# A change to a kernel

A Trainium2 kernel in raw Bass. Each change is traced through the code before it is run; then its result is given, and at the end why.

## The inputs

From the reference program:

~~~python
kernel_name = 'mk_cond_resid_d4_seqx_r4_20ee24'
~~~

The reference program's inputs, by name, type and shape:

~~~text
x: float32 [4, 512, 512]
cond_2048: float32 [4, 512]
L0_cond_W_emb: float32 [512, 1024]
L0_cond_b_emb: float32 [1024]
L0_cond_g_norm: float32 [512]
L0_cond_W_qkv: float32 [512, 1536]
L0_cond_g_q: float32 [32]
L0_cond_g_k: float32 [32]
L0_cond_W_out: float32 [512, 512]
L1_cond_W_ih: float32 [512, 1536]
L1_cond_W_hh: float32 [512, 1536]
L1_cond_b_ih: float32 [1536]
L1_cond_b_hh: float32 [1536]
L3_cond_b: float32 [512]
~~~

## The kernel

This version passes the check below. Parts that the changes do not touch are left out, as marked.

~~~python
import math
import concourse.bass as bass
from concourse import mybir
from contextlib import ExitStack
F32 = mybir.dt.float32
BF16 = mybir.dt.bfloat16
ALU = mybir.AluOpType
ACT = mybir.ActivationFunctionType
AX = mybir.AxisListType
B, T, D, HEADS = 4, 512, 512, 16
P = 128
C = D // P
NG = 4
DH = D // HEADS
TAPS = B
PAD = TAPS - 1
TP = T + PAD
TB = T // P
# ... lines 19 to 26 stand in the diff
        def sem(name):
# ... lines 28 to 34 stand in the diff
        arena = sb("arena", [P, 36608])
        def at(first, n):
            return arena[:, first:first + n]
        used = [0]
        def take(n):
            used[0] += n
            return at(used[0] - n, n)
        w_all = take(C * 3 * D)
        wqk = w_all[:, 0:8 * D].rearrange("p (c s k n) -> p c s k n", c=C, s=2, k=C)
        wv = w_all[:, 8 * D:12 * D].rearrange("p (k n) -> p k n", k=C)
# ... lines 45 to 55 left out
        NPT = 3
# ... lines 57 to 65 left out
        ident_h = sb("ident_h", [P, P], BF16)
        top = sb("top", [P, 2, TB * NG])
        top_h = sb("top_h", [P, TB, P], BF16)
        mT = sb("mT", [P, T], BF16)
        modT = sb("modT", [P, 2, C, B])
        sT = sb("sT", [P, 2, C, 32])
        gqs = sb("gqs", [P, 1])
        eps = sb("eps", [P, 1])
        tap = sb("tap", [P, TAPS, NI])
# ... lines 75 to 81 stand in the diff
        l_x = [sem(f"l_x{b}") for b in range(1, B)]
        l_qk = [sem(f"l_qk{c}") for c in range(C)]
        d_const, g_const = sem("d_const"), sem("g_const")
        p_emb, d_turn, d_mod, d_wout = sem("p_emb"), sem("d_turn"), sem("d_mod"), sem("d_wout")
        a_xsq, g_xsq, p_xs, a_rx = sem("a_xsq"), sem("g_xsq"), sem("p_xs"), sem("a_rx")
        d_xn, g_xn = sem("d_xn"), sem("g_xn")
        p_proj, a_raw, a_sq = [[sem(f"{n}_{s}") for s in "qk"] for n in ("p_proj", "a_raw", "a_sq")]
# ... lines 89 to 91 left out
        d_hi = sem("d_hi")
        p_st, a_exp, p_pv, g_acc = sem("p_st"), sem("a_exp"), sem("p_pv"), sem("g_acc")
        p_sum, a_lsum, a_rsum, d_o = sem("p_sum"), sem("a_lsum"), sem("a_rsum"), sem("d_o")
        wrz = at(0, 8 * D).rearrange("p (k n) -> p k n", k=C)
        wn = at(8 * D, 4 * D).rearrange("p (k n) -> p k n", k=C)
        n_early = at(8192, C * 3 * P).rearrange("p (c b t) -> p c b t", c=C, b=3)
        gi_n = at(9728, NI * (T + 1)).rearrange("p (i t) -> p i t", i=NI)
# ... lines 99 to 105 stand in the diff
        g_unit, g_take, g_last, g_n = sem("g_unit"), sem("g_take"), sem("g_last"), sem("g_n")
        g_store = [sem(f"g_store{b}") for b in range(B)]
        s_ring = [sem("s_ring0"), sem("s_ring1")]
        s_first = sem("s_first")
        UNIT = (("n", 0), ("n", 1), (0, 0), (0, 1), ("n", 2), (1, 0), (1, 1), ("n", 3), (2, 0), (2, 1))
        FINAL, LAST_N = (PQ, PK, 0, 1), (SS, OB, PQ, PK)
        def broadcast(v):
            return v.rearrange("(a n) -> a n", a=1).broadcast_to([P, v.shape[0]])
        def gate_of(c):
            return gi_n.rearrange("p (h b c) t -> p h c b t", h=2, c=2)[:, c // 2, c % 2]
# ... lines 116 to 122 stand in the diff
        used[0] = 33840
        def tile(shape):
            v = take(math.prod(shape[1:]))
            if len(shape) == 2:
                return v
            if len(shape) == 3:
# ... lines 129 to 155 stand in the diff
        def has_out(n):
            return n >= 4 and n % 4 < 2
        def v_of(n, i):
            return n // 4 + 1, 2 * (n % 2) + i
        def out_of(n, i):
# ... lines 161 to 166 stand in the diff
            @block.sync
            def _(e):
                for c in range(0, 2):
                    e.dma_start(seq_cb[:, c, 0, PAD:TP], x[:, c, 0, :]).then_inc(l_x0[c], 16)
                e.dma_start(vecT[:].rearrange("p c r -> p (c r)"), vec).then_inc(l_vec, 16)
                e.wait_ge(l_emb[1], 16)
                for c in range(2):
                    e.dma_start(wqk[:, c].rearrange("p s k n -> p (s k n)"), w_qk[:, c, :]).then_inc(l_qk[c], 16)
                e.dma_start(wv.rearrange("p k n -> p (k n)"), w_v).then_inc(l_v, 16)
                for c in range(2, C):
                    e.dma_start(wqk[:, c].rearrange("p s k n -> p (s k n)"), w_qk[:, c, :]).then_inc(l_qk[c], 16)
                e.dma_start(seq_cb[:, :, 1, PAD:TP], x[:, :, 1, :]).then_inc(l_x[0], 16)
# ... lines 179 to 185 stand in the diff
                    e.wait_ge(p_proj[s], NS)
                e.dma_start(w_all[:, 0:8 * D], w_rz).then_inc(s_wih, 16)
                for s in range(2):
                    e.wait_ge(d_n[s], NS)
                e.dma_start(bias_rz, broadcast(b_rz[0:2 * D])).then_inc(g_bias, 16)
                e.dma_start(bias_hh, broadcast(b_rz[2 * D:4 * D])).then_inc(g_bias, 16)
                for b in range(B - 1):
                    e.wait_ge(g_take, UNIT.index((b, 1)) + 1)
# ... lines 194 to 208 stand in the diff
            def _(e):
                def wait(sem_, n):
                    e.wait_ge(sem_, n)
                    e.sem_inc(s_apart, 1)
                def add_shift(b):
                    for c in range(C):
                        wait(d_xn, C * b + c + 1)
# ... lines 216 to 222 left out
                def add_third(n):
                    wait(g_acc, 3 * n + 1)
                    wait(a_exp, 8 * n + 6)
                    e.tensor_tensor(acc, acc, pT[:, (4 * n + 2) % NPT], ALU.add).then_inc(g_acc, 1)
                def add_last(n):
                    wait(g_acc, 3 * n + 2)
                    wait(a_exp, 8 * n + 8)
                    e.tensor_tensor(acc, acc, pT[:, (4 * n + 3) % NPT], ALU.add).then_inc(g_acc, 1)
                def add_squares(b):
                    wait(a_xsq, C * b + C)
# ... lines 233 to 239 stand in the diff
                e.memset(seq[:, :, 0:PAD], 0.0).then_inc(g_const, 1)
                for n in range(NS):
                    add_first(n)
                    if has_x(n):
                        add_shift(n // 4 + 1)
                    add_third(n)
                    if n and has_x(n + 1):
# ... lines 247 to 252 stand in the diff
                    if b:
                        e.wait_ge(l_x[b - 1], 16)
                        e.wait_ge(p_xs, x_products(b - 1))
                    for c in range(C):
                        if b == 0:
                            e.wait_ge(l_x0[c], 16)
                        e.activation(xsq[:, c], seq_cb[:, c, b, PAD:TP], ACT.Square).then_inc(a_xsq, 1)
# ... lines 260 to 365 left out
            def _(e):
# ... lines 367 to 409 left out
                def take(u):
                    e.wait_ge(g_unit, u + 1)
                    b, q = UNIT[u]
                    if b == "n":
                        e.tensor_copy(n_early[:, q].rearrange("p b t -> p (b t)"), bank[PQ + u % 2][:, 0:3 * P]
                                      ).then_inc(g_take, 1)
                    else:
                        if b == 2 and q == 0:
                            e.wait_ge(g_store[0], P // 32 * 16)
                        part = slice(D * q, D * q + D)
                        e.tensor_tensor(stg[b][:, part], bank[PQ + u % 2], bias_rz[:, part], ALU.add).then_inc(g_take, 1)
# ... lines 421 to 504 left out
                e.memset(ring.rearrange("p s n -> p (s n)"), 0.0).then_inc(g_clear, 1)
                for c in range(C):
                    e.wait_ge(p_out, C * (B - 1) + c + 1)
# ... lines 508 to 522 stand in the diff
                    e.wait_ge(g_last, q + 1)
                    e.tensor_tensor(stg[B - 1][:, part], bank[2 + q], bias_rz[:, part], ALU.add).then_inc(g_take, 1)
            @block.tensor
            def _(e):
                def product(dst, w, v, start, stop):
                    for g in range(NG):
                        rows = slice(32 * g, 32 * g + 32)
                        last = e.matmul(dst[rows], w[:, rows], v, start=start, stop=stop)
# ... lines 531 to 543 left out
                def project(s, n, chunks):
                    b, c = divmod(n, C)
                    for k in chunks:
# ... lines 547 to 557 left out
                        last = product(bank[PQ + s], wqk[:, c, s, k], xnT[:, k], k == 0, k == C - 1)
# ... lines 559 to 584 left out
                def value_tile(n, i, chunks):
                    b, t = v_of(n, i)
                    for k in chunks:
# ... lines 588 to 596 left out
                        last = product(bank[PQ + i], xnT[:, k, P * t:P * t + P], wv[:, k], k == 0, k == C - 1)
                        if k == C - 1:
                            last.then_inc(p_v, 1)
                def out_tile(n, i, chunks):
                    b, c = out_of(n, i)
                    for k in chunks:
# ... lines 603 to 611 left out
                        last = product(bank[PQ + i], wout[:, k, P * c:P * c + P], oT[:, b % 2, k], k == 0, k == C - 1)
# ... lines 613 to 619 left out
                def scores(n, j):
# ... lines 621 to 627 left out
                    for g in range(NG):
                        q = slice(32 * g, 32 * g + 32)
                        last = e.matmul(bank[g], qT[q, n % 3, P * j:P * j + P], kT[q, n % 3], start=True, stop=True)
                    last.then_inc(p_s, 1)
                def gates(first, last):
                    rows = slice(PAD, PAD + P)
# ... lines 634 to 662 left out
                def gates_last():
                    rows = slice(PAD, PAD + P)
# ... lines 665 to 675 left out
                def turn_tops(n):
# ... lines 677 to 681 left out
                    for t in range(TB):
                        last = product(bank[SS][:, P * t:P * t + P], top_h[:, t], ident_h[:], True, True)
                    last.then_inc(p_top, 1)
                def shifted(n, j):
# ... lines 686 to 694 left out
                    for g in range(NG):
                        q = slice(32 * g, 32 * g + 32)
                        last = e.matmul(bank[g], ones_h[q, :], mT[q, :], start=False, stop=True)
                        if g % 2:
                            last.then_inc(p_st, 1)
                def weigh(n, j):
# ... lines 701 to 708 left out
                    for g in range(NG):
                        h = slice(P * c + 32 * g, P * c + 32 * g + 32)
                        last = e.matmul(bank[OB][32 * g:32 * g + 32], v_nat[:, b % 2, j, h], pT[:, i % NPT, g],
                                        start=j == 0, stop=j == TB - 1)
                    last.then_inc(p_pv, 1)
                def sums(n):
# ... lines 715 to 719 left out
                    for i, src in enumerate(terms):
                        for g in range(NG):
                            last = e.matmul(bank[SS][32 * g:32 * g + 32], ones[:, 0:32], src[:, g], start=i == 0,
# ... lines 723 to 734 left out
                for k in range(C):
                    e.wait_ge(l_emb[k], 16)
                    for G in range(NG):
                        last = e.matmul(bank[PQ][32 * G:32 * G + B, 0:256], vecT[:, k, 0:B], wemb[:, k, :, G, :],
# ... lines 739 to 800 left out
                for j in range(4):
# ... lines 802 to 805 left out
                    if j < 3:
                        gates(19 + 5 * j - (j == 0), 21 + 5 * j)
                gates(34, C * len(UNIT))
# ... lines 809 to 811 left out
                for c in (2, 3, 0, 1):
                    out_last(c, range(C - 1))
# ... lines 814 to 834 stand in the diff
        ended = at(6144, 6 * wide)
        def conv_part(i, held=prd):
            return held[:, wide * i:wide * i + wide].rearrange("p (i s) -> p i s", s=NB)
        def along(v):
            return v.rearrange("p (i s) -> p i s", s=1).broadcast_to([P, NI, NB])
        def conv_product(e, src, k, t, held=prd):
            return e.tensor_tensor(conv_part(k, held), along(tap[:, k]), src[:, :, bass.ds(t + k, NB)], ALU.mult)
        def conv_add(e, dst, a, b, held=prd):
# ... lines 843 to 845 left out
        def store(e, first, n, item, items):
# ... lines 847 to 851 left out
            e.dma_start(out[:, item:item + items, first:first + n], seq[:, item:item + items, first:first + n]).then_inc(s_store, 16)
        with nc.Block() as block:
            @block.sync
            def _(e):
                def bring_rz(q, v):
                    if q >= NRZ:
# ... lines 858 to 876 stand in the diff
                    skip = RZ_AT[-2] + AW - first if first == RZ_AT[-1] else 0
                    rows = gi_d[g].rearrange("b t j n -> (b t) (j n)")
                    e.dma_start(rows[:, first + skip:first + AW], blk[:, q % 2, skip:AW]).then_inc(s_kept[q % 2], 16)
                def next_half(first):
                    if first % 32 == 0 and first >= P:
                        done = len(RZ_AT) * (first // 32 - P // 32 + 1)
# ... lines 883 to 886 left out
                for i in range(2):
                    e.sem_inc(s_kept[i], 16)
                for v in range(2):
                    bring_rz(0, v)
                bring_n(0)
                for q in range(P // 32):
# ... lines 893 to 900 stand in the diff
                        if q + 1 < BODIES:
                            for v in range(2):
                                e.wait_ge(st["s_rzpart"], 2 * q + v + 1)
                                bring_rz(q + 1, v)
                            e.wait_ge(st["s_npart"], q + 1)
# ... lines 906 to 908 left out
                    if step > P and step % P in (16, 20, 24, 28):
                        store(e, *stores[4 * (step // P - 1) + (step % P - 16) // 4])
                e.wait_ge(st["s_seed_z"], 2 * T)
                e.sem_inc(s_ring[0], 16 * NG)
                for s in stores[4 * (TB - 1):]:
                    store(e, *s)
# ... lines 915 to 959 stand in the diff
                    if q >= NRZ:
                        e.sem_inc(st["s_ataken"], 1)
                        return
                    first = RZ_BLOCKS[q][1]
                    e.wait_ge(s_kept[q % 2], 16 * (1 + q // 2))
                    e.tensor_tensor(blk[:, q % 2], bank[FA][:, 0:AW], bias_rz[:, first:first + AW], ALU.add
                                    ).then_inc(st["s_ataken"], 1)
                def seed_n(r):
# ... lines 968 to 994 stand in the diff
                for src in (seq, seq2):
                    n = 0 if src is seq else 7
# ... lines 997 to 1003 left out
                    if src is seq:
                        e.tensor_tensor(seq2[:, :, t + PAD:T + PAD], conv_part(4, ended), conv_part(5, ended), ALU.add).then_inc(done, 1)
                        e.wait_ge(done, n + 7)
                    else:
                        conv_add(e, 4, 4, 5, ended).then_inc(done, 1)
                        e.wait_ge(done, n + 7)
                        e.tensor_tensor(seq[:, :, t:T], conv_part(4, ended), along(b3x[:]), ALU.add).then_inc(done, 1)
# ... lines 1011 to 1030 stand in the diff
                    for v in range(RING):
                        u = v % 2
# ... lines 1033 to 1140 stand in the diff
            @block.gpsimd
            def _(e):
                e.wait_ge(st["s_clear"], N_CLEAR)
                s = st["s_pool"]
                def wait(sem_, n):
                    e.wait_ge(sem_, n)
                    e.sem_inc(s_apart, 1)
# ... lines 1148 to 1195 left out
_INS = ['x', 'cond_2048', 'L0_cond_W_emb', 'L0_cond_b_emb', 'L0_cond_g_norm', 'L0_cond_W_qkv', 'L0_cond_g_q',
        'L0_cond_g_k', 'L0_cond_W_out', 'L1_cond_W_ih', 'L1_cond_W_hh', 'L1_cond_b_ih', 'L1_cond_b_hh', 'L3_cond_b']
def kernel(**inputs):
# ... lines 1199 to 1201 left out
    x, cond, W_emb, b_emb, g_norm, W_qkv, g_q, g_k, W_out, W_ih, W_hh, b_ih, b_hh, b3 = [np.asarray(inputs[n]) for n in _INS]
    def rows(w):
        return w.reshape(C, P, -1).transpose(1, 0, 2)
    def by_group(w):
        return w.reshape(-1, w.shape[-1] // D, C, NG, DH).transpose(0, 1, 3, 2, 4).reshape(w.shape)
# ... lines 1207 to 1210 left out
    def by_head(g):
        return np.broadcast_to(np.tile(g, NG)[:, None], (P, C))
    columns = [by_feature(cond[b]) for b in range(B)] + [by_feature(g_norm), by_feature(b3)]
# ... lines 1214 to 1216 left out
    laid = {
        "x": x.transpose(2, 0, 1).reshape(C, P, B, T).transpose(1, 0, 2, 3),
        "vec": np.stack(columns, axis=2).reshape(P, C * NR),
        "w_emb": rows(by_group(W_emb)).reshape(P, -1),
        "w_qk": qk.reshape(P, C, -1),
        "w_v": rows(W_qkv[:, 2 * D:3 * D]).reshape(P, -1),
# ... lines 1223 to 1229 stand in the diff
    nc = bacc.Bacc("TRN2", target_bir_lowering=False, num_devices=1)
    arrays, args = {}, []
    for name, a in laid.items():
        a = np.ascontiguousarray(a)
        arrays[f"in_{name}"] = a
        args.append(nc.dram_tensor(f"in_{name}", a.shape, mybir.dt.from_np(a.dtype), kind="ExternalInput").ap())
    args.append(nc.dram_tensor("out_0", (P, NI, T), F32, kind="ExternalOutput").ap())
    build(nc, *args)
    r = run_bass_kernel_spmd(nc, [arrays], core_ids=[0])
    return r.results[0]["out_0"].reshape(P, C, B, T).transpose(2, 3, 1, 0).reshape(B, T, D)
~~~

## The check

Each version is built for the chip and then run in the instruction-level simulator with its race detector on. The run must end, and the outputs must be finite and agree with the reference within bounds. A version can fail by a data race, a semaphore race, a deadlock, NaN or inf, wrong values, a read of memory that it has not written, or a refusal by the build. The simulator fills memory that was never written with NaN and refuses most reads of bytes that still belong to an earlier tile.

## Change 1, to the kernel above

~~~diff
--- before.py
+++ after.py
@@ -19,8 +19,9 @@
 NI = C * B
 EPS = 1e-6
 NS = C * B
+PARTS = 3
 R_COND, R_GN, R_B3, R_BES, R_BEH, R_BN, R_GQ, R_GK, NR = 0, 4, 5, 6, 7, 8, 9, 10, 11
-def build(nc, x, vec, w_emb, w_qk, w_v, w_out, w_rz, w_n, w_hh, b_rz, out):
+def build(nc, x, vec, w_emb, w_qk, w_v, w_out, w_rz, w_n, w_hh, w_hn, b_rz, out):
     with ExitStack() as ctx:
         def sb(name, shape, dt=F32):
             return ctx.enter_context(nc.sbuf_tensor(name, shape, dt))
@@ -28,7 +29,10 @@
             return ctx.enter_context(nc.semaphore(name))
         ps = ctx.enter_context(nc.psum_tensor("ps", [P, 8 * 512], F32))
         bank = [ps[:, 512 * i:512 * i + 512] for i in range(8)]
-        whh = sb("whh", [P, C, 3 * D])
+        whh = sb("whh", [P, C, 2 * D])
+        whn = sb("whn", [P, D])
+        wn3 = sb("wn3", [P, C, PARTS, D], BF16)
+        bhn = sb("bhn", [P, P])
         seq = sb("seq", [P, NI, TP])
         vecT = sb("vecT", [P, C, NR])
         ident = sb("ident", [P, P])
@@ -75,7 +79,7 @@
         b3x = sb("b3x", [P, NI])
         seq_cb = seq[:].rearrange("p (c b) t -> p c b t", c=C)
         s_apart = sem("s_apart")
-        s_whh, s_wih, s_brz = sem("s_whh"), sem("s_wih"), sem("s_brz")
+        s_whh, s_wih, s_whn, g_whn, s_bhz = sem("s_whh"), sem("s_wih"), sem("s_whn"), sem("g_whn"), sem("s_bhz")
         PQ, PK, SS, OB = 4, 5, 6, 7
         l_vec, l_v, l_out = sem("l_vec"), sem("l_v"), sem("l_out")
         l_emb, l_x0 = [[sem(f"{n}{k}") for k in range(C)] for n in ("l_emb", "l_x0_")]
@@ -99,7 +103,7 @@
         bias_rz = at(18432, 2 * D)
         bias_hh = at(19456, 2 * D)
         stg = (at(20992, 2 * D), at(22016, 2 * D), at(20992, 2 * D), at(6144, 2 * D))
-        SLOT, RING, HALF = 384, 16, 8
+        SLOT, RING, HALF = 2 * P, 16, 8
         ring = at(19456, RING * SLOT).rearrange("p (s n) -> p s n", s=RING)
         gi_d = nc.dram_tensor("gi_d", (T // 32, B, 32, 2 * NG, P), F32).ap()
         s_wn, g_bias, g_sum, g_clear, s_bhn = sem("s_wn"), sem("g_bias"), sem("g_sum"), sem("g_clear"), sem("s_bhn")
@@ -116,7 +120,7 @@
         def load_ring(e, half, first, batches=B):
             slots = slice(HALF * half, HALF * half + HALF)
             for g in range(NG):
-                e.dma_start(ring[32 * g:32 * g + batches, slots, 0:2 * P],
+                e.dma_start(ring[32 * g:32 * g + batches, slots, :],
                             gi_d[first // 32, 0:batches, first % 32:first % 32 + HALF, 2 * g:2 * g + 2, :].rearrange("b t q n -> b t (q n)")
                             ).then_inc(s_ring[half], 16)
         seq2 = at(25600, NI * TP).rearrange("p (i t) -> p i t", i=NI)
@@ -129,27 +133,35 @@
                 return v.rearrange("p (a b) -> p a b", a=shape[1])
             return v.rearrange("p (a b c) -> p a b c", a=shape[1], b=shape[2])
         NH = NI // 2
-        HS = 3 * NH
-        hb = tile([P, 2, 2, HS + 1])
-        trn = tile([P, 2, 2, P])
+        HS, HW = 3 * NH, PARTS + 1
+        NS5 = PARTS + 2
+        h_all = take(4 * (HS + 1) * HW)
+        hb = h_all.rearrange("p (u h s w) -> p u h s w", u=2, h=2, w=HW)
+        h_tops = h_all.bitcast(BF16).rearrange("p (u h s w e) -> p u h s w e", u=2, h=2, w=HW, e=2)
+        trr = tile([P, 2, 64])
         trz = tile([P, 2, 64])
-        r_d0 = tile([P, 2, 2 * NH])
-        pre = tile([P, 2, 2 * NH])
+        trn = tile([P, 2, 2 * NH * NS5])
+        r_d0 = tile([P, 2, NH * NS5])
+        pre = tile([P, 2, NH * NS5])
         z_d0 = tile([P, 2, HS])
         prd = tile([P, 8 * NI * 2 * TAPS])
-        st = {n: sem(n) for n in ("s_clear", "s_open", "s_h", "s_rn", "s_z", "s_tr", "s_sig", "s_pre",
-                                  "s_tanh", "s_seed_rn", "s_seed_z", "s_x3", "s_pool", "s_rzpart", "s_ataken", "s_npart", "s_nfree",
-                                  "s_nseed", "s_npair")}
+        st = {n: sem(n) for n in ("s_clear", "s_h", "s_top", "s_p", "s_r", "s_z", "s_n", "s_tr", "s_tz", "s_tn", "s_sig", "s_pre",
+                                  "s_tanh", "s_seed_r", "s_seed_z", "s_seed_n", "s_x3", "s_pool", "s_rzpart", "s_ataken",
+                                  "s_npart", "s_nfree", "s_nseed", "s_npair")}
         s_kept = [sem("s_kept0"), sem("s_kept1")]
         s_apair = [sem("s_apair0"), sem("s_apair1")]
-        RN, RZ, FA, FN = (0, 1), (2, 3), 4, 5
-        N_CLEAR = 8
-        def h_of(u, h):
-            return hb[:, u, h, 0:HS].rearrange("p (i s) -> p i s", s=3)[:, :, 2]
+        R, Z, N, FA, FN = (0, 1), (2, 3), (6, 7), 4, 5
+        N_CLEAR = 15
+        def h_of(u, h, part=0):
+            return hb[:, u, h, 2:HS:3, part]
+        def top_of(u, h, part):
+            return h_tops[:, u, h, 2:HS:3, part, 1]
+        def rest(e, u, h, part):
+            return e.tensor_tensor(h_of(u, h, part + 1), h_of(u, h, part), top_of(u, h, part), ALU.subtract)
         def first_rows(e, groups):
             e.wait_ge(g_take, len(UNIT) + 2)
             for g in groups:
-                e.dma_start(ring[32 * g + B - 1:32 * g + B, :, 0:2 * P],
+                e.dma_start(ring[32 * g + B - 1:32 * g + B, :, :],
                             stg[B - 1][0:RING, 2 * P * g:2 * P * g + 2 * P]).then_inc(s_first, 16)
         def has_v(n):
             return n < 0 or (n % 4 >= 2 and n // 4 + 1 < B)
@@ -161,6 +173,7 @@
             return n // 4 - 1, 2 * (n % 2) + i
         def has_x(n):
             return n in (1, 5, 9)
+        SPLITS, SPLIT_OPS = (2, 3, 6, 7), 2 * PARTS - 1
         def x_products(b):
             return C * min(b + 1, 2) + max(b - 1, 0)
         with nc.Block() as block:
@@ -179,7 +192,16 @@
                 e.dma_start(wout.rearrange("p k n -> p (k n)"), w_out).then_inc(l_out, 16)
                 for b in range(2, B):
                     e.dma_start(seq_cb[:, :, b, PAD:TP], x[:, :, b, :]).then_inc(l_x[b - 1], 16)
+                for k in range(C):
+                    if k:
+                        e.wait_ge(g_whn, SPLIT_OPS * k)
+                    e.dma_start(whn[:], w_hn[:, D * k:D * k + D]).then_inc(s_whn, 16)
                 e.dma_start(whh[:].rearrange("p k n -> p (k n)"), w_hh).then_inc(s_whh, 16)
+                e.wait_ge(s_bhz, 1)
+                for g in range(NG):
+                    v = b_rz[4 * D + P * g:4 * D + P * g + P]
+                    for b in range(B):
+                        e.dma_start(bhn[32 * g + HW * b:32 * g + HW * b + 1, :], v.rearrange("(a n) -> a n", a=1)).then_inc(s_bhn, 16)
                 e.wait_ge(p_v, TB * B)
                 e.dma_start(w_all[:, 8 * D:12 * D], w_n).then_inc(s_wn, 16)
                 for s in range(2):
@@ -194,15 +216,11 @@
                     for q in range(P // 32):
                         e.dma_start(gi_d[q, b].rearrange("t j n -> t (j n)"), stg[b][32 * q:32 * q + 32]).then_inc(g_store[b], 16)
                 e.wait_ge(g_clear, 1)
-                for g in range(NG):
-                    v = b_rz[4 * D + P * g:4 * D + P * g + P]
-                    e.dma_start(ring[32 * g:32 * g + B, :, 2 * P:SLOT],
-                                v.rearrange("(a s n) -> a s n", a=1, s=1).broadcast_to([B, RING, P])).then_inc(s_bhn, 16)
                 for b in range(B - 1):
                     e.wait_ge(g_store[b], P // 32 * 16)
                 for half in range(2):
                     load_ring(e, half, HALF * half, B - 1)
-                e.wait_ge(s_bhn, NG * 16)
+                e.wait_ge(s_bhn, NG * B * 16)
                 e.wait_ge(s_whh, 16)
                 first_rows(e, (0, 1))
             @block.gpsimd
@@ -233,7 +251,16 @@
                     e.tensor_tensor(xsq[:, 0:2], xsq[:, 0:2], xsq[:, 2:4], ALU.add).then_inc(g_xsq, 1)
                     wait(g_xsq, 2 * b - 3)
                     e.tensor_tensor(xsq[:, 0], xsq[:, 0], xsq[:, 1], ALU.add).then_inc(g_xsq, 1)
+                def split_weights(k):
+                    wait(s_whn, 16 * k + 16)
+                    for i in range(PARTS):
+                        if i:
+                            wait(g_whn, SPLIT_OPS * k + 2 * i - 1)
+                            e.tensor_tensor(whn[:], whn[:], wn3[:, k, i - 1], ALU.subtract).then_inc(g_whn, 1)
+                            wait(g_whn, SPLIT_OPS * k + 2 * i)
+                        e.tensor_copy(wn3[:, k, i], whn[:]).then_inc(g_whn, 1)
                 e.memset(ident[:], 0.0).then_inc(g_const, 1)
+                e.memset(bhn[:], 0.0).then_inc(s_bhz, 1)
                 wait(g_const, 1)
                 e.affine_select(out=ident[:], in_=ident[:], compare_op=ALU.not_equal, fill=1.0, base=0,
                                 pattern=[[-1, P]], channel_multiplier=1).then_inc(g_const, 1)
@@ -247,6 +274,8 @@
                         add_squares((n + 1) // 4 + 1)
                     if n + 1 < NS:
                         add_last(n)
+                    if n in SPLITS:
+                        split_weights(SPLITS.index(n))
             @block.scalar
             def _(e):
                 def squares_x(b):
@@ -508,15 +537,21 @@
                     e.tensor_tensor(seq_cb[:, c, B - 1, PAD:TP], seq_cb[:, c, B - 1, PAD:TP], bank[FINAL[c]], ALU.add
                                     ).then_inc(d_out, 1)
                 c = st["s_clear"]
-                for v in (hb.rearrange("p u h w -> p (u h w)"), r_d0, seq2[:, :, 0:PAD],
-                          trn.rearrange("p h q w -> p (h q w)")):
+                for v in (h_all, r_d0, seq2[:, :, 0:PAD], trn.rearrange("p h w -> p (h w)")):
                     e.memset(v, 0.0).then_inc(c, 1)
                 e.memset(z_d0.rearrange("p h w -> p (h w)"), 0.0).then_inc(c, 1)
                 e.wait_ge(c, 5)
                 e.memset(z_d0.rearrange("p h (i s) -> p (h i) s", s=3)[:, :, 1], -1.0).then_inc(c, 1)
+                e.memset(r_d0.rearrange("p h (i s) -> p (h i) s", s=NS5)[:, :, 1:HW], 1.0).then_inc(c, 1)
                 for h in range(2):
                     e.tensor_copy(h_of(0, h).rearrange("p (b c) -> p b c", b=B),
                                   vecT[:, 2 * h:2 * h + 2, 0:B].rearrange("p c b -> p b c")).then_inc(c, 1)
+                for part in range(PARTS - 1):
+                    e.wait_ge(c, 9 + 2 * part)
+                    for h in range(2):
+                        rest(e, 0, h, part).then_inc(c, 1)
+                e.wait_ge(c, 13)
+                e.sem_inc(c, 2)
                 e.memset(gi_n[:, :, T], 0.0)
                 for q in range(2):
                     part = slice(D * q, D * q + D)
@@ -814,21 +849,23 @@
                 for c in range(C):
                     out_last(c, range(C - 1, C))
                 gates_last()
-        AW, NW = 114, 55
+        AW, NW = 57, 55
         CW = 2 * NW
         RZ_AT = [min(AW * j, 2 * D - AW) for j in range(-(-2 * D // AW))]
         N_AT = [min(a, T - NW) for a in range(P, T, NW)]
         RZ_BLOCKS = [(g, first) for g in range(P // 32, T // 32) for first in RZ_AT]
         N_BLOCKS = [(first, c, b) for first in N_AT for c in range(C) for b in (0, 2)]
-        BODIES = 2 * len(N_BLOCKS)
+        BODIES = C * len(N_BLOCKS)
+        AK = (slice(0, C - 1), slice(C - 1, C))
         NRZ = len(RZ_BLOCKS)
-        assert NRZ <= BODIES and 4 * BODIES <= T
+        assert NRZ <= BODIES and 2 * BODIES <= T
         blk = tile([P, 2, AW])
         used[0] = 7168
         a_fixed = tile([P, C, P])
         a_moving = tile([P, C, AW])
-        n_fixed = tile([P, 2, P])
-        n_moving = tile([P, 2, CW])
+        n_fixed = tile([P, P])
+        n_moving = tile([P, CW])
+        assert used[0] <= 8192, used
         NB, POOL_OPS, END_OPS = 8, 8, 15
         wide = NB * NI
         s_store, s_end = sem("out_store"), sem("s_end")
@@ -858,19 +895,19 @@
                         e.sem_inc(s_apair[v], 32)
                         return
                     g, first = RZ_BLOCKS[q]
-                    ks = slice(2 * v, 2 * v + 2)
+                    ks = AK[v]
                     if first == 0:
                         e.dma_start(a_fixed[:, ks, :].rearrange("p k (b t) -> p (k b) t", b=B),
-                                    seq[:, 2 * B * v:2 * B * v + 2 * B, PAD + 32 * g:PAD + 32 * g + 32]).then_inc(s_apair[v], 16)
+                                    seq[:, B * ks.start:B * ks.stop, PAD + 32 * g:PAD + 32 * g + 32]).then_inc(s_apair[v], 16)
                     else:
                         e.sem_inc(s_apair[v], 16)
                     e.dma_start(a_moving[:, ks, :], wrz[:, ks, first:first + AW]).then_inc(s_apair[v], 16)
                 def bring_n(r):
-                    first, c, b = N_BLOCKS[r // 2]
-                    e.dma_start(n_fixed, wn[:, 2 * (r % 2):2 * (r % 2) + 2, P * c:P * c + P]).then_inc(st["s_npair"], 16)
-                    for i in range(2):
-                        e.dma_start(n_moving[:, i].rearrange("p (b t) -> p b t", b=2),
-                                    seq_cb[:, 2 * (r % 2) + i, b:b + 2, PAD + first:PAD + first + NW]).then_inc(st["s_npair"], 16)
+                    first, c, b = N_BLOCKS[r // C]
+                    k = r % C
+                    e.dma_start(n_fixed, wn[:, k, P * c:P * c + P]).then_inc(st["s_npair"], 16)
+                    e.dma_start(n_moving.rearrange("p (b t) -> p b t", b=2),
+                                seq_cb[:, k, b:b + 2, PAD + first:PAD + first + NW]).then_inc(st["s_npair"], 16)
                 def keep(q):
                     e.wait_ge(st["s_ataken"], q + 2)
                     g, first = RZ_BLOCKS[q]
@@ -893,8 +930,8 @@
                     e.dma_start(gi_d[q, B - 1].rearrange("t j n -> t (j n)"), stg[B - 1][32 * q:32 * q + 32]
                                 ).then_inc(g_store[B - 1], 16)
                 e.wait_ge(g_store[B - 1], P // 32 * 16)
-                for q in range(T // 4):
-                    step = 4 * q
+                for q in range(T // 2):
+                    step = 2 * q
                     if step % HALF == 0 and 0 < step < T - HALF:
                         next_half(step + HALF)
                     if q < BODIES:
@@ -915,45 +952,57 @@
                 e.wait_ge(s_store, 16 * len(stores))
             @block.vector
             def _(e):
-                def step(t, u):
+                def step(t, u, gate_op):
                     def count(v):
                         return v if isinstance(v, int) else e.snap(v)
                     half = (count(2 * t + 1), count(2 * t + 2))
-                    h4 = count(2 * t + 4)
-                    n_at = (count(6 * t + 2), count(6 * t + 5))
+                    h_half = (count(2 * t + 3), count(2 * t + 4))
                     now = count(t + PAD)
-                    def turn_rn(h):
-                        e.wait_ge(st["s_rn"], half[h])
-                        for q in range(2):
-                            e.transpose(trn[:, h, q].rearrange("p (i c s) -> p c i s", c=2, s=2)[:, :, :, 0],
-                                        bank[RN[h]][:, 64 * q:64 * q + 64].rearrange("p (c i) -> p c i", c=2)
-                                        ).then_inc(st["s_tr"], 1)
+                    def turn_r(h):
+                        e.wait_ge(st["s_r"], half[h])
+                        e.transpose(trr[:, h].rearrange("p (i c) -> p c i", c=2),
+                                    bank[R[h]][:, 0:64].rearrange("p (c i) -> p c i", c=2)).then_inc(st["s_tr"], 1)
                     def turn_z(h):
                         e.wait_ge(st["s_z"], half[h])
                         e.transpose(trz[:, h].rearrange("p (i c) -> p c i", c=2),
-                                    bank[RZ[h]][:, 0:64].rearrange("p (c i) -> p c i", c=2)
-                                    ).then_inc(st["s_tr"], 1)
+                                    bank[Z[h]][:, 0:64].rearrange("p (c i) -> p c i", c=2)).then_inc(st["s_tz"], 1)
+                    def turn_n(h):
+                        e.wait_ge(st["s_n"], half[h])
+                        e.transpose(trn[:, h].rearrange("p (b c s) -> p c b s", c=2, s=NS5)[:, :, :, 0:HW],
+                                    bank[N[h]][:, 0:64].rearrange("p (c b s) -> p c b s", c=2, s=HW)).then_inc(st["s_tn"], 1)
                     def scan_n(h):
-                        e.wait_ge(st["s_tr"], n_at[h])
-                        e.wait_ge(st["s_sig"], half[h])
-                        e.tensor_tensor_scan(pre[:, h], r_d0[:, h], trn[:, h, 1, 0:2 * NH], 0.0,
+                        for name in (("s_tn", "s_sig"), ("s_sig", "s_tn"))[h]:
+                            e.wait_ge(st[name], half[h])
+                        e.tensor_tensor_scan(pre[:, h], r_d0[:, h], trn[:, h, 0:NH * NS5], 0.0,
                                              ALU.mult, ALU.add).then_inc(st["s_pre"], 1)
                     def scan_h(h):
                         e.wait_ge(st["s_tanh"], half[h])
-                        e.tensor_tensor_scan(hb[:, 1 - u, h, 0:HS], z_d0[:, h], hb[:, u, h, 1:HS + 1], 0.0,
+                        e.tensor_tensor_scan(hb[:, 1 - u, h, 0:HS, 0], z_d0[:, h], hb[:, u, h, 1:HS + 1, 0], 0.0,
                                              ALU.mult, ALU.add).then_inc(st["s_h"], 1)
-                    turn_rn(0)
+                    def second(h):
+                        e.wait_ge(st["s_h"], h_half[h])
+                        rest(e, 1 - u, h, 0).then_inc(st["s_top"], 1)
+                    def third(h):
+                        e.wait_ge(st["s_top"], half[h])
+                        rest(e, 1 - u, h, 1).then_inc(st["s_p"], 1)
+                    turn_r(0)
                     turn_z(0)
+                    turn_n(0)
                     scan_n(0)
-                    turn_rn(1)
+                    turn_r(1)
+                    turn_n(1)
                     scan_h(0)
                     turn_z(1)
                     scan_n(1)
+                    second(0)
+                    gate_op()
+                    third(0)
                     scan_h(1)
-                    e.wait_ge(st["s_h"], h4)
+                    second(1)
+                    third(1)
                     x_now = seq[:, :, bass.ds(now, 1)].rearrange("p (h c b) t -> p h c (b t)", h=2, c=2)
                     e.tensor_tensor(x_now, x_now,
-                                    hb[:, 1 - u, :, 0:HS].rearrange("p h (b c s) -> p h c b s", c=2, s=3)[:, :, :, :, 2],
+                                    hb[:, 1 - u, :, 2:HS:3, 0].rearrange("p h (b c) -> p h c b", c=2),
                                     ALU.add).then_inc(st["s_x3"], 1)
                 def take_rz(q):
                     e.wait_ge(st["s_rzpart"], 2 * q + 2)
@@ -968,27 +1017,27 @@
                     if r:
                         e.wait_ge(st["s_nfree"], r)
                     c = N_BLOCKS[r][1]
-                    e.tensor_copy(bank[FN][:, 0:CW], vecT[:, c, R_BN:R_BN + 1].broadcast_to([P, CW])).then_inc(st["s_nseed"], 2)
+                    e.tensor_copy(bank[FN][:, 0:CW], vecT[:, c, R_BN:R_BN + 1].broadcast_to([P, CW])).then_inc(st["s_nseed"], C)
                 def take_n(r):
                     first, c, b = N_BLOCKS[r]
-                    e.wait_ge(st["s_npart"], 2 * r + 2)
+                    e.wait_ge(st["s_npart"], C * r + C)
                     e.tensor_copy(gate_of(c)[:, b:b + 2, first:first + NW], bank[FN][:, 0:CW].rearrange("p (b t) -> p b t", b=2)
                                   ).then_inc(st["s_nfree"], 1)
                 e.wait_ge(st["s_clear"], N_CLEAR)
                 e.sem_inc(st["s_h"], 2)
+                e.sem_inc(st["s_p"], 2)
                 e.sem_inc(st["s_ataken"], 1)
                 seed_n(0)
-                for q in range(BODIES):
-                    for v in range(4):
-                        step(4 * q + v, v % 2)
-                        if v == 0 and q and q % 2 == 0:
-                            seed_n(q // 2)
-                        if v == 2:
-                            take_rz(q)
-                        if v == 3 and q % 2 == 1:
-                            take_n(q // 2)
-                for t in range(4 * BODIES, T):
-                    step(t, t % 2)
+                def gate_ops(t):
+                    q, v = divmod(t, 2)
+                    if v == 1 and q < BODIES:
+                        take_rz(q)
+                    if v == 0 and q % C == 0 and 0 < q <= BODIES:
+                        take_n(q // C - 1)
+                        if q < BODIES:
+                            seed_n(q // C)
+                for t in range(T):
+                    step(t, t % 2, lambda: gate_ops(t))
                 t, done = T - NB, s_end
                 e.wait_ge(st["s_pool"], POOL_OPS * (T // NB - 2) + 5)
                 e.wait_ge(st["s_x3"], T)
@@ -1011,20 +1060,21 @@
             @block.scalar
             def _(e):
                 e.wait_ge(st["s_clear"], N_CLEAR)
-                n_in = trn[:, :, 1, 0:2 * NH].rearrange("p h (i s) -> p h i s", s=2)[:, :, :, 1]
+                n_in = trn[:, :, 0:NH * NS5].rearrange("p h (i s) -> p h i s", s=NS5)[:, :, :, HW]
                 def bring(t):
                     e.activation(n_in, gi_n[:, :, bass.ds(t, 1)].rearrange("p (h i) a -> p h (i a)", h=2), ACT.Copy)
-                def seed_rn(h, s):
-                    e.activation(bank[RN[h]][:, 0:P].rearrange("p (q n) -> p q n", q=2),
-                                 at(19456 + SLOT * s + 64 * h, 512).rearrange("p (q w) -> p q w", q=2)[:, :, 0:64], ACT.Copy).then_inc(st["s_seed_rn"], 1)
+                def seed_r(h, s):
+                    e.activation(bank[R[h]][:, 0:64], ring[:, s, 64 * h:64 * h + 64], ACT.Copy).then_inc(st["s_seed_r"], 1)
                 def seed_z(h, s):
-                    e.activation(bank[RZ[h]][:, 0:64], ring[:, s, P + 64 * h:P + 64 * h + 64], ACT.Copy
+                    e.activation(bank[Z[h]][:, 0:64], ring[:, s, P + 64 * h:P + 64 * h + 64], ACT.Copy
                                  ).then_inc(st["s_seed_z"], 1)
+                def seed_n(h):
+                    e.activation(bank[N[h]][:, 0:64], bhn[:, 64 * h:64 * h + 64], ACT.Copy).then_inc(st["s_seed_n"], 1)
                 e.wait_ge(s_ring[0], 16 * NG)
                 e.wait_ge(s_first, 16 * NG)
                 for h in range(2):
-                    seed_rn(h, 0)
-                for h in range(2):
+                    seed_r(h, 0)
+                    seed_n(h)
                     seed_z(h, 0)
                 bring(0)
                 with e.Fori(0, T // RING) as it:
@@ -1033,108 +1083,119 @@
                         t = it * RING + v
                         s = (v + 1) % RING
                         half = (e.snap(2 * t + 1), e.snap(2 * t + 2))
-                        turned = [e.snap(6 * t + i) for i in range(1, 7)]
                         following = e.snap(t + 1)
                         def reset(h):
-                            e.wait_ge(st["s_tr"], turned[3 * h])
-                            e.activation(r_d0[:, h].rearrange("p (i s) -> p i s", s=2)[:, :, 1],
-                                         trn[:, h, 0, 0:2 * NH].rearrange("p (i s) -> p i s", s=2)[:, :, 0],
+                            e.wait_ge(st["s_tr"], half[h])
+                            e.activation(r_d0[:, h].rearrange("p (i s) -> p i s", s=NS5)[:, :, HW], trr[:, h, 0:NH],
                                          ACT.Sigmoid).then_inc(st["s_sig"], 1)
                         def update(h):
-                            e.wait_ge(st["s_tr"], turned[3 * h + 2])
+                            e.wait_ge(st["s_tz"], half[h])
                             e.activation(z_d0[:, h].rearrange("p (i s) -> p i s", s=3)[:, :, 2], trz[:, h, 0:NH],
                                          ACT.Sigmoid)
                         def new(h):
                             e.wait_ge(st["s_pre"], half[h])
-                            e.activation(hb[:, u, h, 1:HS + 1].rearrange("p (i s) -> p i s", s=3)[:, :, 0:3:2],
-                                         pre[:, h].rearrange("p (i s) -> p i s", s=2)[:, :, 1:2].broadcast_to([P, NH, 2]),
+                            e.activation(hb[:, u, h, 1:HS + 1, 0].rearrange("p (i s) -> p i s", s=3)[:, :, 0:3:2],
+                                         pre[:, h].rearrange("p (i s) -> p i s", s=NS5)[:, :, HW:HW + 1].broadcast_to([P, NH, 2]),
                                          ACT.Tanh).then_inc(st["s_tanh"], 1)
                         if s % HALF == 0:
                             e.wait_ge(s_ring[s // HALF], (it + (1 if s else 2)) * (16 * NG))
                         reset(0)
-                        e.wait_ge(st["s_tr"], turned[1])
-                        seed_rn(0, s)
+                        seed_r(0, s)
+                        e.wait_ge(st["s_tz"], half[0])
+                        seed_z(0, s)
                         update(0)
                         new(0)
+                        e.wait_ge(st["s_tn"], half[0])
+                        seed_n(0)
                         reset(1)
-                        e.wait_ge(st["s_tr"], turned[4])
-                        seed_rn(1, s)
+                        seed_r(1, s)
                         update(1)
                         new(1)
-                        seed_z(0, s)
+                        e.wait_ge(st["s_tn"], half[1])
+                        seed_n(1)
+                        bring(following)
+                        e.wait_ge(st["s_tz"], half[1])
                         seed_z(1, s)
-                        bring(following)
             @block.tensor
             def _(e):
-                wv = whh[:].rearrange("p c (q G n) -> p c q G n", q=3, G=NG)
-                rn, z = slice(0, 3, 2), slice(1, 2)
-                def products(u, dst, gates, h, k2):
-                    n = len(range(3)[gates]) * 64
+                wv = whh[:].rearrange("p c (q G n) -> p c q G n", q=2, G=NG)
+                wp = wn3[:].rearrange("p c s (G n) -> p c s G n", G=NG)
+                def products(u, dst, gate, h, k2):
                     for k in (2 * k2, 2 * k2 + 1):
                         hv = h_of(u, k // 2).rearrange("p (b c) -> p b c", c=2)[:, :, k % 2]
                         for G in range(NG):
-                            last = e.matmul(bank[dst[h]][32 * G:32 * G + B, 0:n], hv, wv[:, k, gates, G, 64 * h:64 * h + 64],
+                            last = e.matmul(bank[dst[h]][32 * G:32 * G + B, 0:64], hv, wv[:, k, gate, G, 64 * h:64 * h + 64],
                                             start=False, stop=k2 == 1 and k == C - 1, skip_group_check=True)
+                    return last
+                def products_n(u, h, k2, stop):
+                    for k in (2 * k2, 2 * k2 + 1):
+                        hv = h_tops[:, u, k // 2, 2:HS:3, :, 1].rearrange("p (b c) w -> p c b w", c=2)[:, k % 2]
+                        for s in range(PARTS):
+                            for G in range(NG):
+                                last = e.matmul(bank[N[h]][32 * G:32 * G + HW * B, 0:64], hv, wp[:, k, s, G, 64 * h:64 * h + 64],
+                                                start=False, stop=stop and k % 2 == 1 and s == PARTS - 1, skip_group_check=True)
                     return last
                 def count(v):
                     return v if isinstance(v, int) else e.snap(v)
                 def begin(t, u):
                     half = (count(2 * t + 1), count(2 * t + 2))
                     e.wait_ge(st["s_h"], half[0])
-                    e.wait_ge(st["s_seed_rn"], half[0])
-                    products(u, RN, rn, 0, 0)
-                    e.wait_ge(st["s_seed_rn"], half[1])
-                    products(u, RN, rn, 1, 0)
+                    e.wait_ge(st["s_seed_r"], half[0])
+                    products(u, R, 0, 0, 0)
+                    e.wait_ge(st["s_seed_z"], half[0])
+                    products(u, Z, 1, 0, 0)
+                    e.wait_ge(st["s_seed_r"], half[1])
+                    products(u, R, 0, 1, 0)
+                    e.wait_ge(st["s_p"], half[0])
+                    e.wait_ge(st["s_seed_n"], half[0])
+                    products_n(u, 0, 0, False)
                 def end(t, u):
                     half = (count(2 * t + 1), count(2 * t + 2))
                     e.wait_ge(st["s_h"], half[1])
-                    products(u, RN, rn, 0, 1).then_inc(st["s_rn"], 1)
-                    e.wait_ge(st["s_seed_z"], half[0])
-                    products(u, RZ, z, 0, 0)
-                    products(u, RZ, z, 0, 1).then_inc(st["s_z"], 1)
-                    products(u, RN, rn, 1, 1).then_inc(st["s_rn"], 1)
+                    products(u, R, 0, 0, 1).then_inc(st["s_r"], 1)
+                    products(u, Z, 1, 0, 1).then_inc(st["s_z"], 1)
+                    e.wait_ge(st["s_p"], half[1])
+                    products_n(u, 0, 1, True).then_inc(st["s_n"], 1)
+                    e.wait_ge(st["s_seed_n"], half[1])
+                    products_n(u, 1, 1, False)
+                    products(u, R, 0, 1, 1).then_inc(st["s_r"], 1)
+                    products_n(u, 1, 0, True).then_inc(st["s_n"], 1)
                     e.wait_ge(st["s_seed_z"], half[1])
-                    products(u, RZ, z, 1, 0)
-                    products(u, RZ, z, 1, 1).then_inc(st["s_z"], 1)
+                    products(u, Z, 1, 1, 0)
+                    products(u, Z, 1, 1, 1).then_inc(st["s_z"], 1)
                 def chunk_rz(k, columns):
                     for g in range(NG):
                         rows = slice(32 * g, 32 * g + 32)
                         last = e.matmul(bank[FA][rows, columns], a_fixed[:, k, rows], a_moving[:, k, columns],
                                         start=k == 0, stop=k == C - 1, skip_group_check=True)
                     return last
-                def chunk_n(k, columns):
+                def chunk_n():
                     for g in range(NG):
                         rows = slice(32 * g, 32 * g + 32)
-                        last = e.matmul(bank[FN][rows, columns], n_fixed[:, k, rows], n_moving[:, k, columns],
-                                        start=False, stop=k == 1, skip_group_check=True)
+                        last = e.matmul(bank[FN][rows, 0:CW], n_fixed[:, rows], n_moving,
+                                        start=False, stop=True, skip_group_check=True)
                     return last
                 def part(v, q):
-                    every, first, second = slice(0, AW), slice(0, AW // 2), slice(AW // 2, AW)
                     if v == 0:
                         e.wait_ge(st["s_ataken"], e.snap(q + 1))
                         e.wait_ge(s_apair[0], e.snap(q * 32 + 32))
-                        chunk_rz(0, every)
-                        chunk_rz(1, first)
-                    elif v == 1:
-                        chunk_rz(1, second).then_inc(st["s_rzpart"], 1)
+                        for k in range(C - 1):
+                            last = chunk_rz(k, slice(0, AW))
+                        last.then_inc(st["s_rzpart"], 1)
+                    else:
                         e.wait_ge(s_apair[1], e.snap(q * 32 + 32))
-                        chunk_rz(2, every)
-                    elif v == 2:
-                        chunk_rz(3, every).then_inc(st["s_rzpart"], 1)
+                        chunk_rz(C - 1, slice(0, AW)).then_inc(st["s_rzpart"], 1)
                         e.wait_ge(st["s_nseed"], e.snap(q + 1))
-                        e.wait_ge(st["s_npair"], e.snap(q * 48 + 48))
-                        chunk_n(0, slice(0, NW))
-                    else:
-                        chunk_n(0, slice(NW, CW))
-                        chunk_n(1, slice(0, CW)).then_inc(st["s_npart"], 1)
+                        e.wait_ge(st["s_npair"], e.snap(q * 32 + 32))
+                        chunk_n().then_inc(st["s_npart"], 1)
                 e.wait_ge(st["s_clear"], N_CLEAR)
                 begin(0, 0)
                 with e.Fori(0, BODIES) as it:
-                    for v in range(4):
-                        end(it * 4 + v, v % 2)
+                    for v in range(2):
+                        end(it * 2 + v, v)
                         part(v, it)
-                        begin(it * 4 + v + 1, (v + 1) % 2)
-                with e.Fori(2 * BODIES, T // 2) as it:
+                        begin(it * 2 + v + 1, 1 - v)
+                with e.Fori(BODIES, T // 2) as it:
                     for v in range(2):
                         end(it * 2 + v, v)
                         begin(it * 2 + v + 1, 1 - v)
@@ -1223,7 +1284,8 @@
         "w_out": rows(W_out).reshape(P, -1),
         "w_rz": rows(rz_blocks(W_ih[:, 0:2 * D])).reshape(P, -1),
         "w_n": rows(W_ih[:, 2 * D:3 * D]).reshape(P, -1),
-        "w_hh": rows(by_group(W_hh)).reshape(P, -1),
+        "w_hh": rows(by_group(W_hh[:, 0:2 * D])).reshape(P, -1),
+        "w_hn": rows(by_group(W_hh[:, 2 * D:3 * D])).reshape(P, -1),
         "b_rz": np.concatenate([rz_blocks(b_ih[None, 0:2 * D]), rz_blocks(b_hh[None, 0:2 * D]), by_group(b_hh[None, 2 * D:3 * D])],
                                axis=1)[0],
     }
~~~

### Trace

1. The hunks, in order.
   - `PARTS = 3`, and a new argument `w_hn`.
   - `whh` shrinks to `[P, C, 2 * D]`. `whn`, `wn3` (BF16) and `bhn` are new SBUF tensors.
   - New semaphores `s_whn`, `g_whn`, `s_bhz`.
   - `SLOT` goes from 384 to 256, and `load_ring` fills whole slots.
   - The state tile gains a part axis (`h_all`, `hb`, `h_tops`). `trr` is new, and `trn`, `r_d0`, `pre` change shape. Banks become R 0/1, Z 2/3, N 6/7, and `N_CLEAR` is 15.
   - Sync loads `whn` four times and `bhn` by 16 DMAs. Pool splits the weights. Vector clears and splits the state.
   - `AW` is 57, `BODIES` is `C * len(N_BLOCKS)`, and the moving tiles shrink.
   - The step, gate, seed and product code is rewritten for Vector, Scalar and Tensor. The host splits `W_hh`.

2. Does the arena hold the new tiles? From 33840: `h_all` 4*25*4 = 400, `trr` 128, `trz` 128, `trn` 160, `r_d0` 80, `pre` 80, `z_d0` 48, `prd` 1024. That ends at 35888, and `blk` 2*57 = 114 ends at 36002, below 36608. From 7168: 512 + 228 + 128 + 110 ends at 8146, so `assert used[0] <= 8192` holds. The arena itself is still `[P, 36608]`.

3. Clear counts. Four memsets and `z_d0` make 5. The -1.0 fill makes 6, the 1.0 fill 7, the copies 9. `part` 0 waits 9 and reaches 11; `part` 1 waits 11 and reaches 13. `sem_inc(c, 2)` gives 15 = `N_CLEAR`. This closes.

4. Weight split. For k: copy 5k+1, subtract 5k+2, copy 5k+3, subtract 5k+4, copy 5k+5, each dependent operation behind a matching wait. Sync waits `SPLIT_OPS * k` before overwriting `whn`: 5, 10, 15. Could sync stall Pool? The x, qk, v and out loads are issued before this wait, and Pool reaches split 2 after n = 6. The printed lines show no cycle.

5. `bhn`. Pool's memset raises `s_bhz`, and sync waits 1 before the row DMAs. Sixteen DMAs give 256 = `NG * B * 16`, awaited before `first_rows`, whose `s_first` Scalar awaits. Rows 32g + 4b carry the bias and the others are zero, so the part sum counts it once.

6. Arithmetic of n. The high halves of three residues cover a float32 significand, and the fourth part stays zero from the memset. `hv` is [P, 4, 4], 16 output rows per group. The turn stores slots 0..3 of five. `r_d0` is 0, 1, 1, 1, r, so the scan forms r * sum + gi_n in slot 4, which `new` reads. The indices b, c, s agree: 4 * 2 * 5 = 40 = `NH * NS5`.

7. Step semaphores. `s_h` and `s_p` start at 2. Step t = 0 brings each to 3 and 4, and `begin(1)` waits 3, `end(1)` waits 4. At t = 511 they reach 1025 and 1026. `s_top` runs 2t+1, 2t+2, matching `third`. `s_seed_n` starts at 2 and step t makes it 2t+4, which `end(t + 1)` needs. Each seed follows the turn that read its bank. `seed_z(0, s)` precedes `update(0)`; can `trz` be overwritten early? `turn_z(0)` of the next step comes after Vector's own `s_tanh` wait, and `new(0)` follows `update(0)` on Scalar, so it cannot.

8. Blocks. `RZ_AT` has 18 entries, the last 967. `NRZ` = 12 * 18 = 216. `N_BLOCKS` = 7 * 4 * 2 = 56, so `BODIES` = 224 and 448 <= 512. `s_apair` rises 32 per q and `s_npair` 32 per r, as awaited. Body q = 4 needs `s_nseed` 5, which `seed_n(1)` at t = 8 makes 8. The last `take_n(55)` is at t = 448 and waits `s_npart` 224; its columns from 457 are brought at t = 456. For group 15 sync needs 216 kept blocks at q = 236. All in time.

9. N banks 6 and 7 accumulate with `start=False`, so the written bits must be set. `LAST_N` products used these banks, but `gates_last` is left out in the part that decides their columns. The printed lines show no fault.

10. SBUF outside the arena. Does it still fit? The change takes 4 * 512 * 4 = 8192 bytes from `whh` and adds `whn` 2048, `wn3` 4*3*512*2 = 12288, `bhn` 512. The net growth is 6656 bytes per partition. The arena was not shortened, although `ring` shrank inside it.

11. Total in bytes per partition, printed tensors only. Large ones: `arena` 146432, `whh` 16384, `whn` 2048, `wn3` 12288, `bhn` 512, `seq` 16*515*4 = 32960. Sum 210624. Small ones: `vecT` 176, `ident` 512, `ident_h` 256, `top` 128, `top_h` 1024, `mT` 1024, `modT` 128, `sT` 1024, `gqs` and `eps` 8, `tap` 256, `b3x` 64. Sum 4600. Total 215224. Tensors declared in the left-out lines, `ones` and `ones_h` among them, only add.

12. The limit. The Trainium skill (SBUF — State Buffer) gives 224 KiB active per partition, less 16 KiB of descriptor scratch, so about 208 KiB = 212992 bytes. The total is above it by at least 2232 bytes. The earlier version comes to 208568 plus the unseen tensors, which leaves 4424 bytes for them, consistent with its having been built. `Bacc("TRN2", ...)` is created with no argument that changes the scratch.

13. Weighing. The recurrence, counts, ring and block schedule trace clean. The space overrun needs no schedule: it would come up at allocation, before any instruction runs. The remaining doubt is whether the builder's limit is really the 208 KiB figure. The forecast is a refusal for lack of SBUF space.

Verdict before the run: the build refuses it (chance of passing: 31 in 100).

### Result

The version was refused by the build.

~~~text
AssertionError: ran out of SBUF while allocating tensor ident_h (dt.bfloat16[128, 128]); need 256B, have 224B (base=229120, top=229344)
  line 1299, in kernel: build(nc, *args)
  line 70, in build: ident_h = sb("ident_h", [P, P], BF16)
  line 27, in sb: return ctx.enter_context(nc.sbuf_tensor(name, shape, dt))
~~~

## Trying a fix

Steps 10 to 12 found it: `ident_h` needs 256B, base 229120 leaves 224B. The printed tensors from `ident_h` through `b3x` need 3968B, so 3744B must go. `whh` is needed only by the recurrence: its space can hold `whn`, `top_h` and `mT`, loading it after their last readers.

~~~diff
--- before.py
+++ after.py
@@ -31,5 +31,5 @@
         bank = [ps[:, 512 * i:512 * i + 512] for i in range(8)]
         whh = sb("whh", [P, C, 2 * D])
-        whn = sb("whn", [P, D])
+        whn = whh[:, 0, 0:D]
         wn3 = sb("wn3", [P, C, PARTS, D], BF16)
         bhn = sb("bhn", [P, P])
@@ -70,6 +70,6 @@
         ident_h = sb("ident_h", [P, P], BF16)
         top = sb("top", [P, 2, TB * NG])
-        top_h = sb("top_h", [P, TB, P], BF16)
-        mT = sb("mT", [P, T], BF16)
+        top_h = whh[:, 1, 0:T // 2].bitcast(BF16).rearrange("p (t n) -> p t n", t=TB)
+        mT = whh[:, 1, T // 2:T].bitcast(BF16)
         modT = sb("modT", [P, 2, C, B])
         sT = sb("sT", [P, 2, C, 32])
@@ -197,5 +197,4 @@
                         e.wait_ge(g_whn, SPLIT_OPS * k)
                     e.dma_start(whn[:], w_hn[:, D * k:D * k + D]).then_inc(s_whn, 16)
-                e.dma_start(whh[:].rearrange("p k n -> p (k n)"), w_hh).then_inc(s_whh, 16)
                 e.wait_ge(s_bhz, 1)
                 for g in range(NG):
@@ -217,4 +216,7 @@
                         e.dma_start(gi_d[q, b].rearrange("t j n -> t (j n)"), stg[b][32 * q:32 * q + 32]).then_inc(g_store[b], 16)
                 e.wait_ge(g_clear, 1)
+                e.wait_ge(p_pv, NS * TB)
+                e.wait_ge(g_whn, SPLIT_OPS * C)
+                e.dma_start(whh[:].rearrange("p k n -> p (k n)"), w_hh).then_inc(s_whh, 16)
                 for b in range(B - 1):
                     e.wait_ge(g_store[b], P // 32 * 16)
~~~

The aliases save 2048 + 1024 + 1024 = 4096B against 3744B, leaving 352B. `p_pv` at 64 follows the last `shifted` read of `mT` and `turn_tops` read of `top_h`; `g_whn` at 20 follows the last split. The existing `s_whh` wait still guards the recurrence. The likely risks are a left-out use of the two tensors and a later fault that the refusal hid; a pass is somewhat more likely than not. Chance of passing: 69 in 100.

The patched version was refused by the build.

~~~text
AssertionError: matmul: the stationary operand (lhsT) lowers to [[73216, 128], [48, 4], [2, 4]], which must be a [K, M] pattern with exactly one free dimension (got 3 dims including the partition dim); slice or rearrange lhsT so its free dims merge (the compiler back end: "RHS AP can only have one free dimension")
  line 1121, in build: @block.tensor
  line 1194, in _: begin(0, 0)
  line 1153, in begin: products_n(u, 0, 0, False)
  line 1137, in products_n: last = e.matmul(bank[N[h]][32 * G:32 * G + HW * B, 0:64], hv, wp[:, k, s, G, 64 * h:64 * h + 64],
~~~

### A second try, on top of the first

The first fault is gone: every SBUF allocation passes, and a refusal that it hid now shows, in `begin(0, 0)`. In `products_n`, `hv` has four batches at BF16 step 48 and four parts at step 2. Steps 48 and 2 cannot merge, since the part step times four is 8, while a stationary operand may have one free dimension. The change's part-innermost `h_all` sets this off. Step 6 accepted `hv` as [P, 4, 4]. A repair needs one step across all sixteen rows without disturbing the scan. Whole parts of `HS` = 24 floats give batch step 6 and part step 24, hence sixteen rows at step 6, ordered part then batch. The bias rows, the turn and the sum slots must follow that order; the transpose block's sixteen zero rows become four extra zero slots per item.

~~~diff
--- before.py
+++ after.py
@@ -135,14 +135,14 @@
         NH = NI // 2
         HS, HW = 3 * NH, PARTS + 1
-        NS5 = PARTS + 2
-        h_all = take(4 * (HS + 1) * HW)
-        hb = h_all.rearrange("p (u h s w) -> p u h s w", u=2, h=2, w=HW)
-        h_tops = h_all.bitcast(BF16).rearrange("p (u h s w e) -> p u h s w e", u=2, h=2, w=HW, e=2)
+        NS5 = 32 // B + 1
+        h_all = take(4 * HS * HW)
+        hb = h_all.rearrange("p (u h s) -> p u h s", u=2, h=2)
+        h_tops = h_all.bitcast(BF16).rearrange("p (u h s e) -> p u h s e", u=2, h=2, e=2)
+        trn = tile([P, 2, NH * NS5])
+        r_d0 = tile([P, 2, NH * NS5])
+        z_d0 = tile([P, 2, HS])
         trr = tile([P, 2, 64])
         trz = tile([P, 2, 64])
-        trn = tile([P, 2, 2 * NH * NS5])
-        r_d0 = tile([P, 2, NH * NS5])
         pre = tile([P, 2, NH * NS5])
-        z_d0 = tile([P, 2, HS])
         prd = tile([P, 8 * NI * 2 * TAPS])
         st = {n: sem(n) for n in ("s_clear", "s_h", "s_top", "s_p", "s_r", "s_z", "s_n", "s_tr", "s_tz", "s_tn", "s_sig", "s_pre",
@@ -154,7 +154,7 @@
         N_CLEAR = 15
         def h_of(u, h, part=0):
-            return hb[:, u, h, 2:HS:3, part]
+            return hb[:, u, h, HS * part + 2:HS * part + HS:3]
         def top_of(u, h, part):
-            return h_tops[:, u, h, 2:HS:3, part, 1]
+            return h_tops[:, u, h, HS * part + 2:HS * part + HS:3, 1]
         def rest(e, u, h, part):
             return e.tensor_tensor(h_of(u, h, part + 1), h_of(u, h, part), top_of(u, h, part), ALU.subtract)
@@ -201,5 +201,5 @@
                     v = b_rz[4 * D + P * g:4 * D + P * g + P]
                     for b in range(B):
-                        e.dma_start(bhn[32 * g + HW * b:32 * g + HW * b + 1, :], v.rearrange("(a n) -> a n", a=1)).then_inc(s_bhn, 16)
+                        e.dma_start(bhn[32 * g + b:32 * g + b + 1, :], v.rearrange("(a n) -> a n", a=1)).then_inc(s_bhn, 16)
                 e.wait_ge(p_v, TB * B)
                 e.dma_start(w_all[:, 8 * D:12 * D], w_n).then_inc(s_wn, 16)
@@ -545,5 +545,5 @@
                 e.wait_ge(c, 5)
                 e.memset(z_d0.rearrange("p h (i s) -> p (h i) s", s=3)[:, :, 1], -1.0).then_inc(c, 1)
-                e.memset(r_d0.rearrange("p h (i s) -> p (h i) s", s=NS5)[:, :, 1:HW], 1.0).then_inc(c, 1)
+                e.memset(r_d0.rearrange("p h (i s) -> p (h i) s", s=NS5)[:, :, 1:NS5 - 1], 1.0).then_inc(c, 1)
                 for h in range(2):
                     e.tensor_copy(h_of(0, h).rearrange("p (b c) -> p b c", b=B),
@@ -971,6 +971,6 @@
                     def turn_n(h):
                         e.wait_ge(st["s_n"], half[h])
-                        e.transpose(trn[:, h].rearrange("p (b c s) -> p c b s", c=2, s=NS5)[:, :, :, 0:HW],
-                                    bank[N[h]][:, 0:64].rearrange("p (c b s) -> p c b s", c=2, s=HW)).then_inc(st["s_tn"], 1)
+                        e.transpose(trn[:, h].rearrange("p (b c s) -> p c s b", c=2, s=NS5)[:, :, 0:NS5 - 1, :],
+                                    bank[N[h]][:, 0:64].rearrange("p (c s b) -> p c s b", c=2, b=B)).then_inc(st["s_tn"], 1)
                     def scan_n(h):
                         for name in (("s_tn", "s_sig"), ("s_sig", "s_tn"))[h]:
@@ -980,5 +980,5 @@
                     def scan_h(h):
                         e.wait_ge(st["s_tanh"], half[h])
-                        e.tensor_tensor_scan(hb[:, 1 - u, h, 0:HS, 0], z_d0[:, h], hb[:, u, h, 1:HS + 1, 0], 0.0,
+                        e.tensor_tensor_scan(hb[:, 1 - u, h, 0:HS], z_d0[:, h], hb[:, u, h, 1:HS + 1], 0.0,
                                              ALU.mult, ALU.add).then_inc(st["s_h"], 1)
                     def second(h):
@@ -1005,5 +1005,5 @@
                     x_now = seq[:, :, bass.ds(now, 1)].rearrange("p (h c b) t -> p h c (b t)", h=2, c=2)
                     e.tensor_tensor(x_now, x_now,
-                                    hb[:, 1 - u, :, 2:HS:3, 0].rearrange("p h (b c) -> p h c b", c=2),
+                                    hb[:, 1 - u, :, 2:HS:3].rearrange("p h (b c) -> p h c b", c=2),
                                     ALU.add).then_inc(st["s_x3"], 1)
                 def take_rz(q):
@@ -1063,5 +1063,5 @@
             def _(e):
                 e.wait_ge(st["s_clear"], N_CLEAR)
-                n_in = trn[:, :, 0:NH * NS5].rearrange("p h (i s) -> p h i s", s=NS5)[:, :, :, HW]
+                n_in = trn[:, :, 0:NH * NS5].rearrange("p h (i s) -> p h i s", s=NS5)[:, :, :, NS5 - 1]
                 def bring(t):
                     e.activation(n_in, gi_n[:, :, bass.ds(t, 1)].rearrange("p (h i) a -> p h (i a)", h=2), ACT.Copy)
@@ -1089,5 +1089,5 @@
                         def reset(h):
                             e.wait_ge(st["s_tr"], half[h])
-                            e.activation(r_d0[:, h].rearrange("p (i s) -> p i s", s=NS5)[:, :, HW], trr[:, h, 0:NH],
+                            e.activation(r_d0[:, h].rearrange("p (i s) -> p i s", s=NS5)[:, :, NS5 - 1], trr[:, h, 0:NH],
                                          ACT.Sigmoid).then_inc(st["s_sig"], 1)
                         def update(h):
@@ -1097,6 +1097,6 @@
                         def new(h):
                             e.wait_ge(st["s_pre"], half[h])
-                            e.activation(hb[:, u, h, 1:HS + 1, 0].rearrange("p (i s) -> p i s", s=3)[:, :, 0:3:2],
-                                         pre[:, h].rearrange("p (i s) -> p i s", s=NS5)[:, :, HW:HW + 1].broadcast_to([P, NH, 2]),
+                            e.activation(hb[:, u, h, 1:HS + 1].rearrange("p (i s) -> p i s", s=3)[:, :, 0:3:2],
+                                         pre[:, h].rearrange("p (i s) -> p i s", s=NS5)[:, :, NS5 - 1:NS5].broadcast_to([P, NH, 2]),
                                          ACT.Tanh).then_inc(st["s_tanh"], 1)
                         if s % HALF == 0:
@@ -1132,5 +1132,5 @@
                 def products_n(u, h, k2, stop):
                     for k in (2 * k2, 2 * k2 + 1):
-                        hv = h_tops[:, u, k // 2, 2:HS:3, :, 1].rearrange("p (b c) w -> p c b w", c=2)[:, k % 2]
+                        hv = h_tops[:, u, k // 2, 2 + 3 * (k % 2):HS * HW:6, 1]
                         for s in range(PARTS):
                             for G in range(NG):
~~~

`hv` becomes sixteen elements at BF16 step 12, one free dimension. Slot 24, which `new` writes, is an unused slot of part 1. Nine slots per item still end with r times the sum plus the input gate. `blk` ends at 36098, inside the arena, and the memset tiles end at 34560. The risks are a race that the refusals hid, the written bits of banks 6 and 7, and an unseen limit on the turn's pattern; a pass is slightly more likely than not. Chance of passing: 58 in 100.

The patched version passed the check.

The patch cures both faults for the check; it was not run on a chip. The `whh` load gives up its early place and now waits for `p_pv`. By shape alone the first try's "3968B" is 3912, which would leave 3688 to go and 408 over; its figures round `gqs` and `eps` up to 32 bytes each, which no printed line shows. That `top_h` and `mT` have no later reader rests on left-out lines. No run tested a hunk alone.

## Why change 1 failed

All SBUF tensors share one per-partition budget; the Trainium skill (SBUF — State Buffer) sets its size and the DMA scratch taken from it. Shrinking a view such as `ring` inside a fixed `arena` frees nothing for separate tensors. Before the change the other declarations fitted, with the third gate still inside `whh`; `whn`, `wn3` and `bhn` take more than `whh` gives back.

The second rule comes from the build: a matmul's stationary operand may have a single free dimension, so several axes must merge into one step. Earlier `hv` took only the batch axis, which has one step.

On a chip. The build refuses this version, so no program exists and nothing reaches a chip.

The trace in hindsight. The forecast was right, and step 11 decided it: its 215224 recounts correctly. Step 12 put the limit at "212992 bytes". The message's top of 229344 less 16384 gives at most 212960, so the overrun of the printed tensors is at least 2264, and the earlier version's room was at most 4392, where the step says "leaves 4424 bytes".

Step 6 gave `hv` the right shape but did not test whether its two free axes merge, and step 13 called the recurrence clean. The second refusal refutes that, and the trace named no second fault.

Step 9 rested on the left-out part of `gates_last`; the patched version passed with banks 6 and 7 still accumulating with `start=False`, which settles that doubt for the check. The state tiles that steps 2 and 6 traced were laid out anew, so the pass does not test the figures for those tiles.

To carry over. When a change adds persistent SBUF tensors beside a fixed-size arena, add up every printed tensor in bytes per partition together with the DMA scratch, and check what pays for the growth. When it adds an axis to a matmul's stationary operand, check that the free axes merge into one step.
